# State-space sequence mixing, cross-attention and gated feed-forward decoder layer

A Trainium2 kernel in raw Bass, and a series of changes to it. Each change is traced through the code, then its result is given.

The kernel runs a decoder layer as hand-scheduled engine programs, each with one instruction stream per engine and semaphores as the only order between engines. The mixer normalises 32 token tiles of 128 rows, scans chunk states on VectorE, forms chunk outputs on TensorE in PSUM, and lets ScalarE evacuate them; GpSimd scales the normalised rows and masks the tiles in `TG`. The attention and feed-forward program handles eight blocks of 512 tokens, with attention of block i + 1 interleaved into the feed-forward of block i. It also folds the low bits of the raw weights into a flag, and a separate program guarded by `e.If(needed(e))` recomputes the feed-forward part from `x2d`. Buffers with two slots alternate by index parity, and most reuses wait on a count that the last reader raised.

## The inputs

The reference program's inputs, by name, type and shape:

~~~text
x: float32 [4, 1024, 256]
ctx_1024: float32 [4, 64, 256]
L0_attn_log_A: float32 [256, 64]
L0_attn_B_param: float32 [256, 64]
L0_attn_C_param: float32 [256, 64]
L0_attn_D_param: float32 [256]
L0_attn_log_dt: float32 [256]
L0_attn_ln_gamma: float32 [256]
L0_attn_ln_beta: float32 [256]
L0_attn_W_out: float32 [256, 256]
L0_attn_b_out: float32 [256]
L0_xattn_W_out: float32 [256, 256]
L0_xattn_b_out: float32 [256]
L0_ffn_w1_w: float32 [1024, 256]
L0_ffn_w1_s: float32 [1024]
L0_ffn_w2_w: float32 [1024, 256]
L0_ffn_w2_s: float32 [1024]
L0_ffn_h1_w: float32 [1024, 1024]
L0_ffn_h1_s: float32 [1024]
L0_ffn_h2_w: float32 [1024, 1024]
L0_ffn_h2_s: float32 [1024]
L0_ffn_w3_w: float32 [256, 1024]
L0_ffn_w3_s: float32 [256]
~~~

## The kernel

This version passes the check below. Parts that the changes do not touch are left out, as marked.

~~~python
import numpy as np
import concourse.bass as bass
from concourse import mybir
from contextlib import ExitStack
F32 = mybir.dt.float32
F32R = mybir.dt.float32r
I32 = mybir.dt.int32
ACT = mybir.ActivationFunctionType
ALU = mybir.AluOpType
AX = mybir.AxisListType
P = 128
BATCH, T, DM = 4, 1024, 256
N = 64
L = 64
CH = T // L
BC = BATCH * CH
TOK = BATCH * T
TILES = TOK // P
KEYS, HEADS, HD = 64, 16, 16
HID = 1024
BLK = 512
NBLK = TOK // BLK
TPB = BLK // P
EPS = 1e-5
DH = DM // P
HC = HID // P
OCT = 8
GRP = 16
NGRP = DM // GRP
def mixer_program(nc, ctx, a, t):
    def sb(name, shape, dt=F32):
        return ctx.enter_context(nc.sbuf_tensor(name, shape, dt))
    def sem(name):
        return ctx.enter_context(nc.semaphore(name))
    V = sb("V", [P, DM, BC])
# ... lines 36 to 65 left out
    TG = [ring[:, 1024 * k:1024 * (k + 1)] for k in range(2)]
    EE = [ring[:, 1024 * (2 + k):1024 * (3 + k)] for k in range(2)]
# ... lines 68 to 98 left out
    NW = 3 + HC
    EARLY = 5
    def tg_load(e, g, p):
        e.dma_start(TG[p][0:L, :], bass.AP(t["kr_h"], g * (GRP * L), [[1, L], [1, GRP * L]])).then_inc(T_in[p], 16)
# ... lines 103 to 106 left out
    def _(e):
# ... lines 108 to 113 left out
        for k in range(TILES // 4):
            e.dma_start(xres[:, 4 * k:4 * k + 4, :], xv[k]).then_inc(x_in, 16)
        e.dma_start(edit[N:N + 1, 0, :], a["Dp"].rearrange("(o d) -> o d", o=1)).then_inc(d_in, 16)
        e.wait_ge(coef, 4)
        e.dma_start(alS.rearrange("(h p) n -> p h n", p=P), al2[:, :, 0, :]).then_inc(al_st, 16)
# ... lines 119 to 154 left out
    def _(e):
        e.memset(ident[:, :], 0.0).then_inc(const, 1)
        e.memset(rev[:, :], 0.0).then_inc(const, 1)
        e.memset(ones[:, :], 1.0).then_inc(const, 1)
        e.memset(mhalf[:, :], -0.5).then_inc(const, 1)
        e.iota(esc[:, :], [[0, 1]], base=-L, channel_multiplier=1, allow_small_or_imprecise_dtypes=True).then_inc(const, 1)
        e.wait_ge(const, 5)
        e.affine_select(out=ident[:, :], in_=ident[:, :], compare_op=ALU.not_equal, fill=1.0, base=0,
                        pattern=[[-1, P]], channel_multiplier=1).then_inc(const, 1)
        for h in range(2):
            blk = rev[64 * h:64 * h + 64, 64 * h:64 * h + 64]
            e.wait_ge(const, 6 + h)
            e.affine_select(out=blk, in_=blk, compare_op=ALU.not_equal, fill=1.0, base=-63,
                            pattern=[[1, 64]], channel_multiplier=1).then_inc(const, 1)
        e.wait_ge(const, 8)
        e.dma_start(kr[:, DM * L:DM * L + L], rev[0:1, L:2 * L]).then_inc(kr_pad, 16)
        e.wait_ge(coef_t, 1)
        e.wait_ge(al_st, 16)
        for p in range(2):
            e.memset(EE[p][N:P, :], 0.0).then_inc(ezero, 1)
        def inverse(g):
            e.wait_ge(var_rdy, 2 * g + 2)
            e.tensor_tensor(rs[:, :, bass.ds(4 * g, 4)], sv[:, :, bass.ds(4 * g, 4)], mhalf[:, :, :], ALU.pow).then_inc(powd, 1)
        def gamma(g):
            for j in range(4):
                e.wait_ge(z_rdy, 4 * g + (j + 1))
                e.tensor_tensor(zt[:, j, :], zt[:, j, :], gam[:, :], ALU.mult).then_inc(z_g, 1)
        e.wait_ge(ezero, 2)
        inverse(0)
        e.wait_ge(bc_in, 48)
        with e.Fori(0, TILES // 4 - 1) as g:
            inverse(g + 1)
            gamma(g)
        gamma(TILES // 4 - 1)
        def mask(g, p, turn):
            e.wait_ge(T_in[p], 16 * turn)
            e.sem_inc(step_g, 1)
            v = TG[p][0:L, :].rearrange("p (d t) -> p d t", d=GRP)
            e.affine_select(out=v, in_=v, compare_op=ALU.is_ge, fill=0.0, base=L - 1,
                            pattern=[[0, GRP], [-1, L]], channel_multiplier=-1).then_inc(t_mask, 1)
        with e.Fori(0, NGRP // 2) as it:
            for p in range(2):
                mask(2 * it + p, p, it + 1)
        with e.Fori(0, NBLK // 2) as it:
            for p in range(2):
                e.wait_ge(zb_rdy, 8 * it + 4 * (p + 1))
                for j in range(4):
                    v = zb[p][:, j * DM:(j + 1) * DM]
                    e.tensor_tensor(v, v, bo[:, :], ALU.add).then_inc(zb_b, 1)
    @block.scalar
    def _(e):
# ... lines 206 to 212 left out
        def w_evac(u, dst, src):
            e.wait_ge(w_t, u + 1)
            e.activation(dst, src, ACT.Copy).then_inc(w_ev, 1)
        for u in range(2):
            w_evac(u, t["w1T"][:, :, 512 * u:512 * u + 512].rearrange("p k (c o) -> p c k o", c=4),
# ... lines 218 to 223 left out
        def row_store(u):
            e.wait_ge(k_ev, u + 1)
            e.dma_start(kr[0, u * 2048:(u + 1) * 2048].rearrange("(q m) -> q m", q=4), ksb[0:P:32, u % 4, :]).then_inc(kr_st[u % 4], 16)
        for u in range(8):
            e.wait_ge(k_ps, u + 1)
            if u >= 4:
                e.wait_ge(kr_st[u % 4], 16)
            e.activation(ksb[:, u % 4, :], kps[u % 2], ACT.Copy).then_inc(k_ev, 1)
            if u >= 1:
                row_store(u - 1)
        row_store(7)
        def norm_apply(g):
            e.wait_ge(nm_rdy, g + 1)
            for j in range(4):
                tile = 4 * g + j
                e.wait_ge(zt_free, tile + 1)
                e.activation(zt[:, j, :].unsqueeze(1), xres[:, bass.ds(tile, 1), :], ACT.Identity,
                             bias=ng[:, 1, bass.ds(tile, 1)], scale=rs[:, 1, bass.ds(tile, 1)]).then_inc(z_rdy, 1)
        with e.Fori(0, HC // 2 - 1) as k:
            for q in range(2):
                norm_apply(2 * k + q)
                h1_evac(2 * k + (q + 2), q)
        norm_apply(6)
        norm_apply(7)
        e.wait_ge(const, 8)
        e.wait_ge(g_row, 8)
        def prep(g, p, turn):
            e.wait_ge(A_in[p], 16 * turn)
            e.activation(EE[p][0:L, :], EE[p][0:L, :], ACT.Exp, scale=esc[:, :]).then_inc(e_rdy, 1)
            e.activation(TG[p][N:P, :], Vf[N:P, bass.ds(g * (GRP * L), GRP * L)], ACT.Copy).then_inc(g_cp, 1)
        def turns(it, half, last):
            for q in range(4):
                o = 4 * it + q
                e.wait_ge(y_ps, o + 1)
                e.activation(Vf[64 * half:64 * half + 64, bass.ds(o * 512 - half * (P * BC), 512)], yps[q % 2][0:L, :], ACT.Copy).then_inc(y_out, 1)
                if q % 2 == 1 and not last:
                    prep(2 * it + (2 + q // 2), q // 2, it + 2)
        for k in range(4):
            e.wait_ge(kr_st[k], 32)
        prep(0, 0, 1)
        prep(1, 1, 1)
        half_turns = NGRP // 4
        with e.Fori(0, half_turns) as it:
            turns(it, 0, False)
        with e.Fori(half_turns, 2 * half_turns - 1) as it:
            turns(it, 1, False)
        turns(2 * half_turns - 1, 1, True)
        with e.Fori(0, NBLK // 2) as it:
            for p in range(2):
                for j in range(4):
                    tile = 8 * it + (4 * p + j)
                    if j == 0:
                        e.wait_ge(x1_rdy, 2 * it + p)
                    e.activation(zb[p][:, j * DM:(j + 1) * DM].unsqueeze(1), xres[:, bass.ds(tile, 1), :], ACT.Identity,
                                 bias=ng[:, 0, bass.ds(tile, 1)], scale=rs[:, 0, bass.ds(tile, 1)]).then_inc(zb_rdy, 1)
                e.wait_ge(y_t, 2 * it + (p + 1))
                e.activation(yT[p].rearrange("p (h c t) -> p c h t", h=DH, c=8),
                             pair[p][:, :].rearrange("p (c h t) -> p c h t", c=8, h=DH), ACT.Copy).then_inc(y_tev, 1)
    @block.vector
    def _(e):
        e.wait_ge(exps, 2)
        for h in range(DH):
            for d in range(2):
                e.tensor_scalar(al2[:, h, d, :], natA[:, h, :], dtc[:, 2 + h:3 + h], None, ALU.mult).then_inc(coef, 1)
        e.tensor_tensor(natB, natB, natC, ALU.mult).then_inc(coef, 1)
        e.wait_ge(coef, 5)
        for h in range(DH):
            for d in range(2):
                e.tensor_scalar(w2d[:, h, d, :], natB[:, h, :], dtc[:, 2 + h:3 + h], None, ALU.mult).then_inc(coef, 1)
        e.wait_ge(coef_t, 1)
        e.tensor_copy(V[N:P, :, L - 1:L], wT[N:P, :].unsqueeze(2)).then_inc(g_row, 1)
        e.tensor_copy(edit[N:N + 1, 1, :], wT[N:N + 1, :]).then_inc(d_add, 1)
        def double(k):
            n = 2 ** k
            e.wait_ge(pk_done, k + 2)
            e.wait_ge(g_row, k + 1)
            e.tensor_tensor(V[N:P, :, L - 2 * n:L - n], V[N:P, :, L - n:L],
                            pk[N:P, k, :].unsqueeze(2).to_broadcast([N, DM, n]), ALU.mult).then_inc(g_row, 1)
        def stats(g, q):
            e.wait_ge(aggr, 4 * g)
            for j in range(4):
                e.bn_stats(st[:, j, :], xres[:, bass.ds(4 * g + j, 1), :].rearrange("p a d -> p (a d)")).then_inc(stat, 1)
            e.wait_ge(stat, 4 * g + 4)
            e.sem_inc(step_v, 1)
            for j in range(4):
                e.bn_aggr(mv4[:, q, j, :], st[:, j, :]).then_inc(aggr, 1)
            e.wait_ge(aggr, 4 * g + 4)
            here = bass.ds(4 * g, 4)
            e.tensor_scalar_add(sv[:, 0:1, here], mv4[:, q, :, 1].unsqueeze(1), EPS).then_inc(var_rdy, 1)
            e.wait_ge(var_rdy, 2 * g + 1)
            e.scalar_tensor_tensor(sv[:, 1:2, here], sv[:, 0:1, here], EPS, mv4[:, q, :, 1].unsqueeze(1), ALU.mult, ALU.add).then_inc(var_rdy, 1)
        def shifts(g, q):
            e.wait_ge(powd, g + 1)
            e.scalar_tensor_tensor(ng[:, :, bass.ds(4 * g, 4)], mv4[:, q, :, 0].unsqueeze(1).to_broadcast([P, 2, 4]), -1.0,
                                   rs[:, :, bass.ds(4 * g, 4)], ALU.mult, ALU.mult).then_inc(nm_rdy, 1)
        def to_chunks(g):
            for j in range(4):
                tile = 4 * g + j
                e.wait_ge(z_g, tile + 1)
                e.tensor_tensor(V[0:L, :, bass.ds(8 * g + 2 * j, 1)], zt[0:64, j, :].unsqueeze(2), bet[0:64, :].unsqueeze(2), ALU.add)
                e.tensor_tensor(V[0:L, :, bass.ds(8 * g + (2 * j + 1), 1)], zt[64:P, j, :].unsqueeze(2), bet[64:P, :].unsqueeze(2), ALU.add).then_inc(zt_free, 1)
# ... lines 325 to 330 left out
        e.wait_ge(d_add, 1)
        e.wait_ge(g_row, 7)
        first = V[N:N + 1, :, L - 1]
        e.tensor_tensor(first, first, edit[N:N + 1, 0, :], ALU.add).then_inc(d_add, 1)
        e.memset(zt[:, 0, 0:1], 0.0).then_inc(zt_free, 4)
        e.wait_ge(bc_in, 48)
        e.wait_ge(zt_free, 4)
        stats(1, 1)
        shifts(0, 0)
        with e.Fori(0, TILES // 8 - 1) as k:
            for q in range(2):
                stats(2 * k + (q + 2), q)
                shifts(2 * k + (q + 1), 1 - q)
                to_chunks(2 * k + q)
        shifts(7, 1)
        to_chunks(6)
        to_chunks(7)
        e.wait_ge(k_ps, 8)
        e.tensor_copy(first, edit[N:N + 1, 1, :]).then_inc(g_row, 1)
        e.wait_ge(zt_free, TILES + 4)
        for k in range(2):
            e.memset(dec[0:N, k, :], 0.0).then_inc(dec0, 1)
        for k in range(2):
            e.memset(hps[k][0:N, :], 0.0).then_inc(h_scan, 1)
        e.wait_ge(dec0, 2)
        e.memset(dec[N:P, 0, 0:1], 0.0).then_inc(x1_rdy, 1)
        with e.Fori(0, DM // OCT // 4) as it:
            for q in range(4):
                o = 4 * it + q
                dv = dec[0:N, q % 2, :].rearrange("p (d b c) -> p d b c", d=OCT, b=BATCH)[:, :, :, 1:CH]
                e.wait_ge(h_scan, o + 1)
                e.tensor_copy(dv, a64[:, bass.ds(OCT * 4 * it + OCT * q, OCT)].unsqueeze(2).unsqueeze(3).to_broadcast([N, OCT, BATCH, CH - 1])).then_inc(dec_rdy, 1)
                e.wait_ge(dec_rdy, o + 1)
                e.wait_ge(h_ps, o + 1)
                if q % 2 == 0:
                    e.wait_ge(g_cp, 2 * it + (q // 2 + 1))
                e.tensor_tensor_scan(Vf[N:P, bass.ds(2048 * it + 512 * q, 512)], dec[0:N, q % 2, :], hps[q % 2][0:N, :], 0.0,
                                     ALU.mult, ALU.add).then_inc(h_scan, 1)
        with e.Fori(0, NBLK // 2) as it:
            for p in range(2):
# ... lines 371 to 377 left out
    def _(e):
# ... lines 379 to 389 left out
        for u in range(EARLY):
# ... lines 391 to 393 left out
            w_transposes(u, wps[u % 2], [stage[:, u % 2, n * P:(n + 1) * P] for n in range(4 if u == 2 else 8)])
        e.wait_ge(g_row, 7)
        e.wait_ge(d_add, 2)
        for u in range(8):
            if u >= 2:
                e.wait_ge(k_ev, u - 1)
            for q in range(4):
                c = u * 32 + q * 8
                ins = e.matmul(kps[u % 2][32 * q:32 * q + 32, :], ones[N:P, 0:32], Vf[N:P, c * L:(c + 8) * L], start=True, stop=True)
            ins.then_inc(k_ps, 1)
        with e.Fori(0, HC // 2 - 1) as k:
            for q in range(2):
# ... lines 406 to 408 left out
        e.wait_ge(zt_free, TILES + 4)
        e.wait_ge(ezero, 2)
        def states(o8, q, first_wait):
            e.wait_ge(*first_wait)
# ... lines 413 to 418 left out
        def outputs(o8, q):
# ... lines 420 to 424 left out
            ins.then_inc(y_ps, 1)
        def turn(it, last):
            for q in range(4):
                if not (last and q == 3):
# ... lines 429 to 431 left out
                if q % 2 == 0:
                    e.wait_ge(t_mask, 2 * it + (q // 2 + 1))
                    e.wait_ge(g_cp, 2 * it + (q // 2 + 1))
                e.wait_ge(h_scan, 4 * it + (q + 3))
                if not (isinstance(it, int) and 4 * it + q < 2):
                    e.wait_ge(y_out, 4 * it + (q - 1))
# ... lines 438 to 444 left out
        def y_transposes(i):
            if i >= 2:
                e.wait_ge(y_tev, i - 1)
            for c in range(8):
                ins = e.transpose(pair[i % 2][:, c * P:(c + 1) * P], V[:, 0:P, 8 * i + c], rev[:, :])
            ins.then_inc(y_t, 1)
        def project(i):
            e.wait_ge(y_tev, i + 1)
            if i >= 2:
                e.wait_ge(x1a, i - 1)
# ... lines 455 to 466 left out
def attention_ffn_program(nc, ctx, a, t):
    def sb(name, shape, dt=F32):
        return ctx.enter_context(nc.sbuf_tensor(name, shape, dt))
    def sem(name):
        return ctx.enter_context(nc.semaphore(name))
# ... lines 472 to 496 left out
    most = sb("most", [P, 1], I32)
    warm = sb("warm", [P, 2])
    bit_row = bits[0:1, :]
    pair, ident, scl = t["pair"], t["ident"], t["scl"]
    x1d, x2d = t["x1d"], t["x2d"]
    w1T, h1T, h2T = t["w1T"], t["h1T"], t["h2T"]
    stage = [vb[:, :, :].rearrange("p a t -> p (a t)"), sg[:, :, :].rearrange("p a t -> p (a t)")]
    context = xr[0:KEYS, :].rearrange("p (b d) -> p b d", b=BATCH)
    t_ps = [pair[3][:, 512 * k:512 * (k + 1)] for k in range(2)]
    h_ps = [pair[k // 2][:, 512 * (k % 2):512 * (k % 2) + 512] for k in range(4)]
    sc1, sc2, sch, sc3 = scl[:, 0:8], scl[:, 8:16], (scl[:, 16:24], scl[:, 24:32]), scl[:, 32:34]
    w_in = [sem("pw_in0"), sem("pw_in1")]
    names = ("pw_t", "pw_ev", "c_in", "xbo_in", "mk", "pc_t", "k_rdy", "v_rdy2", "vb0", "keys_in",
             "stat2", "aggr2", "var_rdy", "rstd", "nat_rdy", "nat_t", "x1b", "sc_ps", "mx", "sub", "exped", "summed", "rcp", "p_rdy",
             "p_t", "t_ev", "av", "wo_ps", "x2a", "x2_rdy", "z_hi", "z_lo", "mm", "sg_rdy", "v_rdy", "hi", "lo", "o_ev", "o_t", "fin1", "fin",
             "x1_in", "v_in", "xr_in", "x2_st", "out_st", "step_v2", "step_s2", "raw_in", "checked", "folded", "col_st", "row_in", "flagged", "warm", "step_g2")
    S = {n: sem(n) for n in names}
    def blk_rows(d, i):
        return d.rearrange("(k j p) d -> k p j d", j=TPB, p=P)[bass.ds(i, 1)].rearrange("a p j d -> (a p) j d")
    w2v = a["w2"].rearrange("(u c p) k -> u p c k", c=4, p=P)
    w3v = a["w3"].rearrange("(u p) k -> u p k", p=P)
    h2v = a["h2"].rearrange("(u p) k -> u p k", p=P)
    xwv = a["xW"].rearrange("(c p) k -> p c k", p=P)
    NW = 5 + HC
    UNITS_AT = [4, 6, 8, 10, 13]
    raw_wide = [a[n].rearrange("(i p) k -> i p k", p=P) for n in ("h1", "h2")]
    raw_narrow = [a["w1"].rearrange("(i p) k -> i p k", p=P), a["w2"].rearrange("(i p) k -> i p k", p=P),
                  a["w3"].rearrange("(i r) (q k) -> i (r q) k", i=NBLK, q=4)]
    sg_flat = sg[:, :, :].rearrange("p a t -> p (a t)")
    CHECK = [10, 11, 12]
    TURN = [2, 5, 8, 11]
    SCORES_AT = [1, 3, 6]
    VALUES_AT = [6, 12]
    block = ctx.enter_context(nc.Block())
    @block.sync
    def _(e):
# ... lines 533 to 545 left out
        def attn_loads(j):
            e.wait_ge(S["x2_st"], 16 * j)
            e.sem_inc(S["step_s2"], 1)
            e.wait_ge(S["nat_rdy"], 8 * j)
            e.dma_start(x1t[:, :].rearrange("p (j d) -> p j d", j=TPB), blk_rows(x1d, j)).then_inc(S["x1_in"], 16)
            e.wait_ge(S["av"], 2 * j)
            seq = j // (T // BLK)
            for d in range(2):
                e.dma_start(vblk[KEYS * d:KEYS * (d + 1), :], a["ctx"][bass.ds(seq, 1)].rearrange("a s d -> (a s) d")).then_inc(S["v_in"], 16)
        def x2_store(j):
            e.wait_ge(S["x2_rdy"], j + 1)
            e.dma_start(blk_rows(x2d, j), x1t[:, :].rearrange("p (j d) -> p j d", j=TPB)).then_inc(S["x2_st"], 16)
        def res_load(i):
            e.wait_ge(S["x2_st"], 16 * i + 16)
            e.wait_ge(S["out_st"], 16 * i)
            e.dma_start(xr[:, :].rearrange("p (j d) -> p j d", j=TPB), blk_rows(x2d, i)).then_inc(S["xr_in"], 16)
        def raw_loads(i):
            for k, src in enumerate(raw_wide):
                e.wait_ge(*((S["v_rdy"], 8 * i + 8) if k == 0 else (S["checked"], 12 * i + 5)))
                e.dma_start(sg_flat, src[bass.ds(i, 1)].rearrange("a p k -> (a p) k")).then_inc(S["raw_in"], 16)
            e.wait_ge(S["checked"], 12 * i + 9)
            for k, src in enumerate(raw_narrow):
                e.dma_start(sg_flat[:, k * DM:(k + 1) * DM], src[bass.ds(i, 1)].rearrange("a p k -> (a p) k")).then_inc(S["raw_in"], 16)
        def out_store(i):
            e.wait_ge(S["fin"], i + 1)
            e.dma_start(blk_rows(a["out"].rearrange("b t d -> (b t) d"), i), xr[:, :].rearrange("p (j d) -> p j d", j=TPB)).then_inc(S["out_st"], 16)
        attn_loads(0)
        e.dma_start(xbo[:, :], a["xb"].partition_broadcast(P)).then_inc(S["xbo_in"], 16)
# ... lines 574 to 588 left out
        raw_loads(NBLK - 1)
        e.wait_ge(S["folded"], 2)
        e.dma_start(t["flag_col"], most[:, :]).then_inc(S["col_st"], 16)
        e.wait_ge(S["col_st"], 16)
        e.dma_start(bit_row, t["flag_col"].rearrange("p o -> o p")).then_inc(S["row_in"], 16)
        out_store(NBLK - 1)
        e.wait_ge(S["out_st"], 16 * NBLK)
    @block.gpsimd
    def _(e):
# ... lines 598 to 610 left out
                v = x1t[:, m * DM:(m + 1) * DM]
                e.tensor_tensor(v, v, xbo[:, :], ALU.add).then_inc(S["x1b"], 1)
        def keys(j):
            e.wait_ge(S["sc_ps"], 4 * j)
            for h in range(DH):
                src = keysT[:, bass.ds(j % NBLK // (T // BLK) * (DH * KEYS) + h * KEYS, KEYS)].unsqueeze(1).to_broadcast([P, 8, KEYS])
                e.tensor_tensor(kblk[:, h * BLK:(h + 1) * BLK].rearrange("p (g k) -> p g k", g=8), src,
                                hmask[:, :].unsqueeze(2).to_broadcast([P, 8, KEYS]), ALU.mult).then_inc(S["k_rdy"], 1)
        def values_clear(j):
            e.wait_ge(S["v_in"], 32 * j + 32)
            for d in range(2):
                e.wait_ge(S["v_rdy2"], 2 * j + d)
                e.sem_inc(S["step_g2"], 1)
                heads = vblk[KEYS * d:KEYS * (d + 1), :].rearrange("p (r g d) -> p r g d", g=2, d=HD)
                e.memset(heads[:, :, 1 - d, :], 0.0).then_inc(S["v_rdy2"], 1)
            e.wait_ge(S["v_rdy2"], 2 * j + 2)
        def body(i, attn):
            if attn:
                rstd(2 * i + 2)
            for m in range(HC - 2):
                e.wait_ge(S["hi"], 24 * i + (m + 1))
                e.tensor_tensor(h1[1][:, m, :], vb[:, m % 2, :], h1[0][:, m, :], ALU.subtract).then_inc(S["lo"], 1)
            if attn:
                values_clear(i + 1)
                out_bias(i + 1)
# ... lines 636 to 649 left out
    def _(e):
        def w_evac(u, dst, src):
            e.wait_ge(S["pw_t"], u + 1)
            e.activation(dst, src, ACT.Copy).then_inc(S["pw_ev"], 1)
        def unit_evac(u):
            src = pair[u % 2][:, :]
            if u < 2:
                w_evac(u, w2T[:, :, 512 * u:512 * u + 512].rearrange("p k (c o) -> p c k o", c=4), src.rearrange("p (c k o) -> p c k o", c=4, k=DH))
            elif u < NW - 1:
                dst = w3T[:, :, P * (u - 2):P * (u - 1)] if u < 4 else h2T[:, :, P * (u - 4):P * (u - 3)]
                w_evac(u, dst, src.rearrange("p (k o) -> p k o", k=HC))
            else:
                w_evac(u, xwoT[:, :, :].rearrange("p k (c o) -> p c k o", c=2), src[:, 0:512].rearrange("p (c k o) -> p c k o", c=2, k=DH))
        def table(function, n):
            e.wait_ge(S["warm"], n)
            e.activation(warm[:, 1:2], warm[:, 0:1], function).then_inc(S["warm"], 1)
        def q_evac(j):
            e.wait_ge(S["nat_t"], 2 * j + 1)
            e.activation(qa[:, :, :].rearrange("p a t -> p (a t)"), pair[3][:, :], ACT.Copy).then_inc(S["t_ev"], 1)
        def exp(j, u, n):
            table(ACT.Exp, n)
            e.wait_ge(S["sub"], 4 * j + (u + 1))
            e.activation(prob[:, :, :], prob[:, :, :], ACT.Exp, scale=HD ** -0.5).then_inc(S["exped"], 1)
        def turn_evac(j, u):
# ... lines 674 to 677 left out
            e.activation(pT[:, :, first:first + 2 * P].rearrange("p r (b t) -> p b r t", b=2),
                         pair[3][:, :].rearrange("p (b r t) -> p b r t", b=2, r=4), ACT.Copy).then_inc(S["t_ev"], 1)
        def av_evac(j, h):
            e.wait_ge(S["av"], 2 * j + (h + 1))
            e.activation(qa[:, h, :], t_ps[h], ACT.Copy).then_inc(S["t_ev"], 1)
        def z_evac(j):
            e.wait_ge(S["nat_t"], 2 * j + 2)
            e.activation(zT[0][:, :], pair[3][:, :], ACT.Copy).then_inc(S["z_hi"], 1)
        def gated(i, attn):
            for m in range(HC + 1):
# ... lines 688 to 693 left out
                if m > 0:
                    e.wait_ge(S["v_rdy"], 8 * i + m)
                    e.activation(h1[0][:, m - 1, :], vb[:, (m - 1) % 2, :], ACT.Copy).then_inc(S["hi"], 1)
        def hidden(i, s):
            dst = h2 if s < HC else h1
# ... lines 699 to 704 left out
        def out_evac(i, m):
            e.wait_ge(S["mm"], 26 * i + (25 + m))
            e.wait_ge(S["checked"], 12 * i + 13)
            e.activation(sg[:, m, :], h_ps[m], ACT.Copy, scale=sc3[:, m:m + 1]).then_inc(S["o_ev"], 1)
        def body(i, attn):
            j = i + 1
# ... lines 711 to 716 left out
            for s in range(2 * HC):
                hidden(i, s)
                if attn and s in TURN:
                    u = TURN.index(s)
                    turn_evac(j, u)
                    if u < 3:
                        exp(j, u + 1, turns + (2 * u + 3))
                        table(ACT.Gelu, turns + (2 * u + 4))
                if attn and s in VALUES_AT:
                    av_evac(j, VALUES_AT.index(s))
            out_evac(i, 0)
            if attn:
                z_evac(j)
            out_evac(i, 1)
        e.wait_ge(S["pc_t"], 1)
        e.activation(keysT[:, :], pair[3][:, 0:BATCH * DH * KEYS], ACT.Copy).then_inc(S["keys_in"], 1)
        for u in range(UNITS_AT[0]):
            unit_evac(u)
        q_evac(0)
        e.wait_ge(S["vb0"], 1)
        for u in range(4):
            for w in range(UNITS_AT[u], UNITS_AT[u + 1]):
                unit_evac(w)
            exp(0, u, u)
            turn_evac(0, u)
            if u % 2 == 1:
                av_evac(0, u // 2)
        z_evac(0)
        with e.Fori(0, NBLK - 1) as i:
            body(i, True)
        body(NBLK - 1, False)
    @block.vector
    def _(e):
        e.memset(bits[:, :], 0).then_inc(S["checked"], 1)
        e.memset(warm[:, :], 0.0).then_inc(S["vb0"], 1)
        def stats(n):
            for m in range(TPB):
                e.bn_stats(st[:, m, :], x1t[:, m * DM:(m + 1) * DM]).then_inc(S["stat2"], 1)
            e.wait_ge(S["stat2"], 4 * n + 4)
            e.wait_ge(S["nat_rdy"], 4 * n)
            e.sem_inc(S["step_v2"], 1)
            for m in range(TPB):
                e.bn_aggr(mv[:, m, :], st[:, m, :]).then_inc(S["aggr2"], 1)
            e.wait_ge(S["aggr2"], 4 * n + 4)
            e.tensor_scalar_add(ve, mv[:, :, 1], EPS).then_inc(S["var_rdy"], 1)
        def normed(n):
            e.wait_ge(S["rstd"], n + 1)
            e.wait_ge(S["nat_t"], n)
            for m in range(TPB):
                e.tensor_scalar(nat[:, m, :], x1t[:, m * DM:(m + 1) * DM], mv[:, m, 0:1], rs[:, m:m + 1], ALU.subtract, ALU.mult).then_inc(S["nat_rdy"], 1)
# ... lines 767 to 772 left out
        def maxima(j, u):
            e.wait_ge(S["sc_ps"], 4 * j + (u + 1))
            e.tensor_reduce(red[:, 0, :, :], s4, AX.X, ALU.max).then_inc(S["mx"], 1)
        def shifted(j, u):
            e.wait_ge(S["mx"], 4 * j + (u + 1))
            if u > 0:
                e.wait_ge(S["p_t"], 4 * j + u)
            e.tensor_tensor(p4, s4, spread(0), ALU.subtract).then_inc(S["sub"], 1)
        def normalised(j, u):
            e.wait_ge(S["exped"], 4 * j + (u + 1))
            e.tensor_reduce(red[:, 1, :, :], p4, AX.X, ALU.add).then_inc(S["summed"], 1)
            e.wait_ge(S["summed"], 4 * j + (u + 1))
            e.reciprocal(red[:, 2, :, :], red[:, 1, :, :]).then_inc(S["rcp"], 1)
            e.wait_ge(S["rcp"], 4 * j + (u + 1))
            e.tensor_tensor(p4, p4, spread(2), ALU.mult).then_inc(S["p_rdy"], 1)
        def residual(j):
            e.wait_ge(S["wo_ps"], j + 1)
            e.wait_ge(S["x1b"], 4 * j + 4)
            e.tensor_tensor(x1t[:, :], pair[3][:, :], x1t[:, :], ALU.add).then_inc(S["x2_rdy"], 1)
            e.wait_ge(S["x2_rdy"], j + 1)
# ... lines 793 to 795 left out
        def low(i, n, dst):
            e.wait_ge(S["hi"], 24 * i + (n + 1))
            e.tensor_tensor(dst[1][:, n % HC, :], vb[:, n % 2, :], dst[0][:, n % HC, :], ALU.subtract).then_inc(S["lo"], 1)
        def checked(i, k):
            e.wait_ge(S["raw_in"], 80 * i + (16, 32, 80)[k])
            raw = sg_flat.bitcast(I32)
            folds = ((0, 512, 512), (0, 256, 256), (0, P, P)) if k < 2 else ((0, DM, DM), (0, 2 * DM, DM), (0, P, P))
            for n, (to, other, width) in enumerate(folds):
                e.wait_ge(S["checked"], 12 * i + (4 * k + n + 1))
                e.tensor_tensor(raw[:, to:to + width], raw[:, to:to + width], raw[:, other:other + width], ALU.bitwise_or).then_inc(S["checked"], 1)
            e.wait_ge(S["checked"], 12 * i + (4 * k + 4))
            e.tensor_tensor(bits[:, :], bits[:, :], raw[:, 0:P], ALU.bitwise_or).then_inc(S["checked"], 1)
        def body(i, attn):
            j = i + 1
            if attn:
                e.wait_ge(S["x1_in"], 16 * j + 16)
                stats(2 * j)
            for m in range(HC):
# ... lines 814 to 843 left out
            else:
                e.wait_ge(S["checked"], 12 * NBLK + 1)
                e.tensor_scalar(bits[:, :], bits[:, :], 0xFFF, None, ALU.bitwise_and).then_inc(S["folded"], 1)
                e.wait_ge(S["folded"], 1)
                e.tensor_reduce(most[:, :], bits[:, :], AX.X, ALU.max).then_inc(S["folded"], 1)
                e.wait_ge(S["row_in"], 16)
                e.tensor_reduce(t["flag"][:, :], bit_row, AX.X, ALU.max).then_inc(S["flagged"], 1)
            e.wait_ge(S["o_t"], i + 1)
            e.wait_ge(S["xr_in"], 16 * i + 16)
            e.tensor_tensor(xr[:, :], pair[2][:, :], xr[:, :], ALU.add).then_inc(S["fin"], 1)
        e.wait_ge(S["x1_in"], 16)
        stats(0)
        normed(0)
        maxima(0, 0)
        for u in range(4):
            shifted(0, u)
            if u < 3:
                maxima(0, u + 1)
            normalised(0, u)
        residual(0)
        stats(1)
        normed(1)
        z_lo(0)
        with e.Fori(0, NBLK - 1) as i:
            body(i, True)
        body(NBLK - 1, False)
    @block.tensor
    def _(e):
        e.wait_ge(S["c_in"], 16)
        for b in range(BATCH):
            for h in range(DH):
                c = (DH * b + h) * KEYS
                ins = e.transpose(pair[3][:, c:c + KEYS], context[:, b, h * P:(h + 1) * P], ident[0:KEYS, 0:KEYS])
        ins.then_inc(S["pc_t"], 1)
        def unit_turn(u):
            e.wait_ge(w_in[u % 2], 16 * (u // 2 + 1))
            if u >= 2:
                e.wait_ge(S["pw_ev"], u - 1)
            for n in range(HC if u < NW - 1 else 4):
                ins = e.transpose(pair[u % 2][:, n * P:(n + 1) * P], stage[u % 2][:, n * P:(n + 1) * P], ident[:, :])
            ins.then_inc(S["pw_t"], 1)
# ... lines 885 to 890 left out
        def turn_q(j):
            e.wait_ge(S["z_lo"], j)
            turn_nat(2 * j)
# ... lines 894 to 896 left out
        def scores(j, u):
            if u == 0:
                e.wait_ge(S["t_ev"], 7 * j + 1)
                e.wait_ge(S["k_rdy"], 2 * j + 2)
                if not isinstance(j, int):
                    e.wait_ge(S["fin"], j - 1)
            else:
                e.wait_ge(S["sub"], 4 * j + u)
            h = u // 2
            for b in range(2):
                tile = 2 * (u % 2) + b
                ins = e.matmul(pair[2][:, b * BLK:(b + 1) * BLK], qa[:, h, tile * P:(tile + 1) * P], kblk[:, h * BLK:(h + 1) * BLK], start=True, stop=True)
            ins.then_inc(S["sc_ps"], 1)
        def turn_p(j, u):
            e.wait_ge(S["p_rdy"], 4 * j + (u + 1))
            e.wait_ge(S["t_ev"], 7 * j + (1 + u + u // 2))
            for b in range(2):
                for r in range(4):
                    ins = e.transpose(pair[3][:, b * BLK + r * P:b * BLK + (r + 1) * P], prob[:, b, r * P:(r + 1) * P], ident[:, :])
            ins.then_inc(S["p_t"], 1)
        def values(j, h):
            if h == 0:
                e.wait_ge(S["v_rdy2"], 2 * j + 2)
            e.wait_ge(S["t_ev"], 7 * j + (3 if h == 0 else 6))
            for r in range(4):
                c = (4 * h + r) * 32
                ins = e.matmul(t_ps[h][32 * r:32 * r + 32, :], vblk[:, c:c + 32], pT[:, r, :], start=True, stop=True)
            ins.then_inc(S["av"], 1)
# ... lines 925 to 951 left out
        def hidden(i, s):
# ... lines 953 to 958 left out
            product(i, s, h1T if s < HC else h2T, h1 if s < HC else h2, h_ps[s % 4])
        def last(i, m):
            e.wait_ge(S["hi"], 24 * i + (21 + m))
            product(i, 16 + m, w3T, h1, h_ps[m])
# ... lines 963 to 968 left out
        def body(i, attn):
# ... lines 970 to 976 left out
            for s in range(2 * HC):
# ... lines 978 to 980 left out
                if attn and s in SCORES_AT:
                    scores(j, SCORES_AT.index(s) + 1)
                if attn and s in VALUES_AT:
                    values(j, VALUES_AT.index(s))
                if attn and s == 13:
                    project(j)
            last(i, 0)
            if attn:
                turn_z(j)
            last(i, 1)
            turn_out(i)
        for u in range(UNITS_AT[0]):
            unit_turn(u)
        e.wait_ge(S["keys_in"], 1)
        turn_q(0)
        scores(0, 0)
        for u in range(4):
            for w in range(UNITS_AT[u], UNITS_AT[u + 1]):
                unit_turn(w)
            if u < 3:
                scores(0, u + 1)
            turn_p(0, u)
            if u % 2 == 1:
                values(0, u // 2)
        e.wait_ge(S["pw_ev"], NW)
        project(0)
        turn_z(0)
        with e.Fori(0, NBLK - 1) as i:
            body(i, True)
        body(NBLK - 1, False)
def exact_weights_program(nc, ctx, a, t):
    def sb(name, shape, dt=F32):
        return ctx.enter_context(nc.sbuf_tensor(name, shape, dt))
    def sem(name):
        return ctx.enter_context(nc.semaphore(name))
# ... lines 1016 to 1041 left out
    NARROW, WIDE = (("w1", 0), ("w2", 2), ("w3", 4)), (("h1", 6), ("h2", 6 + HC))
# ... lines 1043 to 1046 left out
    def _(e):
        with e.If(needed(e)):
            for n, base in NARROW:
                for u in range(2):
                    if base > 0:
                        e.wait_ge(w_t, base + u - 1)
                    dst = stage[u][:, :].rearrange("p (c k) -> p c k", c=4) if n != "w3" else stage[u][:, :]
                    e.dma_start(dst, natural[n][u]).then_inc(w_in[u], 16)
            for n, base in WIDE:
                with e.Fori(0, HC // 2) as k:
                    for q in range(2):
                        e.wait_ge(w_t, 2 * k + (base + q - 1))
                        e.dma_start(stage[q][:, :], natural[n][bass.ds(2 * k + q, 1)].rearrange("a p k -> (a p) k")).then_inc(w_in[q], 16)
            with e.Fori(0, NBLK) as i:
                e.wait_ge(out_st, 16 * i)
                e.dma_start(xt3, rows(t["x2d"], i)).then_inc(x_in, 16)
                e.wait_ge(fin, i + 1)
                e.dma_start(rows(a["out"].rearrange("b t d -> (b t) d"), i), xt3).then_inc(out_st, 16)
            e.wait_ge(out_st, 16 * NBLK)
    @block.gpsimd
    def _(e):
        with e.If(needed(e)):
            e.memset(mh, -0.5).then_inc(half, 1)
            e.wait_ge(half, 1)
            with e.Fori(0, NBLK) as i:
                e.wait_ge(var_rdy, i + 1)
                e.tensor_tensor(rs, ve, mh, ALU.pow).then_inc(rstd, 1)
    @block.scalar
    def _(e):
        with e.If(needed(e)):
            for n, base in NARROW:
                for u in range(2):
                    e.wait_ge(w_t, base + u + 1)
                    if n == "w3":
                        e.activation(turned[n][:, :, P * u:P * (u + 1)], pair[u][:, :].rearrange("p (k o) -> p k o", k=HC), ACT.Copy).then_inc(w_ev, 1)
                    else:
                        e.activation(turned[n][:, :, 512 * u:512 * u + 512].rearrange("p k (c o) -> p c k o", c=4),
                                     pair[u][:, :].rearrange("p (c k o) -> p c k o", c=4, k=DH), ACT.Copy).then_inc(w_ev, 1)
            for n, base in WIDE:
                with e.Fori(0, HC // 2) as k:
                    for q in range(2):
                        e.wait_ge(w_t, 2 * k + (base + q + 1))
                        e.activation(turned[n][:, :, bass.ds(2 * P * k + P * q, P)], pair[q][:, :].rearrange("p (k o) -> p k o", k=HC), ACT.Copy).then_inc(w_ev, 1)
            with e.Fori(0, NBLK) as i:
                e.wait_ge(nat_t, i + 1)
                e.activation(zT[:, :], pair[3][:, :], ACT.Copy).then_inc(z_rdy, 1)
                for m in range(HC):
                    e.wait_ge(mm, 26 * i + (m + 1))
                    e.wait_ge(gate_rdy, 8 * i + max(m - 1, 0))
                    e.activation(sg[:, m % 2, :], pair[m % 2][:, 0:512], ACT.Silu, scale=sc1[:, m:m + 1]).then_inc(sg_rdy, 1)
                for s in range(2 * HC):
                    m = s % HC
                    e.wait_ge(mm, 26 * i + (HC + s + 1))
                    e.activation((hb if s < HC else ha)[:, m, :], h_ps[s % 4], ACT.Gelu, scale=sch[s // HC][:, m:m + 1]).then_inc(act_rdy, 1)
                for m in range(DH):
                    e.wait_ge(mm, 26 * i + (25 + m))
                    e.activation(sg[:, m, :], h_ps[m], ACT.Copy, scale=sc3[:, m:m + 1]).then_inc(o_ev, 1)
    @block.vector
    def _(e):
        with e.If(needed(e)):
            with e.Fori(0, NBLK) as i:
                e.wait_ge(x_in, 16 * i + 16)
                for m in range(TPB):
                    e.bn_stats(st[:, m, :], xt[:, m * DM:(m + 1) * DM]).then_inc(stat, 1)
                e.wait_ge(stat, 4 * i + 4)
                e.sem_inc(step_v, 1)
                for m in range(TPB):
                    e.bn_aggr(mv[:, m, :], st[:, m, :]).then_inc(aggr, 1)
                e.wait_ge(aggr, 4 * i + 4)
                e.tensor_scalar_add(ve, mv[:, :, 1], EPS).then_inc(var_rdy, 1)
                e.wait_ge(rstd, i + 1)
                for m in range(TPB):
                    e.tensor_scalar(nat[:, m, :], xt[:, m * DM:(m + 1) * DM], mv[:, m, 0:1], rs[:, m:m + 1], ALU.subtract, ALU.mult).then_inc(nat_rdy, 1)
                for m in range(HC):
                    e.wait_ge(sg_rdy, 8 * i + (m + 1))
                    e.scalar_tensor_tensor(ha[:, m, :], pair[m % 2][:, 512:1024], sc2[:, m:m + 1], sg[:, m % 2, :], ALU.mult, ALU.mult).then_inc(gate_rdy, 1)
                e.wait_ge(o_t, i + 1)
                e.tensor_tensor(xt[:, :], pair[1][:, :], xt[:, :], ALU.add).then_inc(fin, 1)
# ... lines 1125 to 1182 left out
def decoder_layer(nc, a):
    with ExitStack() as ctx:
        t = {}
        t["ident"] = ctx.enter_context(nc.sbuf_tensor("ident", [P, P], F32))
        t["scl"] = ctx.enter_context(nc.sbuf_tensor("scl", [P, 4 * HC + DH], F32))
        t["pair"] = [ctx.enter_context(nc.psum_tensor(f"pair{k}", [P, 1024], F32)) for k in range(4)]
        t["flag"] = ctx.enter_context(nc.sbuf_tensor("flag", [1, 1], I32))
        kr_h = nc.dram_tensor("kernel_rows", [1, DM * L + L], F32, kind="Internal")
        al_h = nc.dram_tensor("alpha_rows", [DM, N], F32, kind="Internal")
        t["kr_h"], t["kr"], t["alS_h"], t["alS"] = kr_h, kr_h.ap(), al_h, al_h.ap()
        t["flag_col"] = nc.dram_tensor("flag_column", [P, 1], I32, kind="Internal").ap()
        t["x1d"] = nc.dram_tensor("x1_rows", [TOK, DM], F32, kind="Internal").ap()
        t["x2d"] = nc.dram_tensor("x2_rows", [TOK, DM], F32, kind="Internal").ap()
        with ExitStack() as shared:
            t["w1T"] = shared.enter_context(nc.sbuf_tensor("w1T", [P, DH, HID], F32R))
            t["h1T"] = shared.enter_context(nc.sbuf_tensor("h1T", [P, HC, HID], F32R))
            t["h2T"] = shared.enter_context(nc.sbuf_tensor("h2T", [P, HC, HID], F32R))
# ... lines 1200 to 1205 left out
_NAMES = {"x": "x", "ctx_1024": "ctx", "L0_attn_log_A": "logA", "L0_attn_B_param": "Bp", "L0_attn_C_param": "Cp",
# ... lines 1207 to 1210 left out
def kernel(**inputs):
# ... lines 1212 to 1215 left out
    for name, short in _NAMES.items():
        v = np.ascontiguousarray(inputs[name])
        arrays[f"in_{short}"] = v
        aps[short] = nc.dram_tensor(f"in_{short}", v.shape, mybir.dt.from_np(v.dtype), kind="ExternalInput").ap()
    aps["out"] = nc.dram_tensor("out", (BATCH, T, DM), F32, kind="ExternalOutput").ap()
# ... lines 1221 to 1224 left out
~~~

## The check

Each version is built for the chip and then run in the instruction-level simulator with its race detector on. The run must end, and the outputs must be finite and agree with the reference within bounds. A version can fail by a data race (a PSUM bank conflict among them), a semaphore race, a deadlock, NaN or inf, wrong values, a read of memory that it has not written, or a refusal by the build. The simulator fills memory that was never written with NaN and refuses most reads of bytes that still belong to an earlier tile.

## Change 1, to the kernel above

~~~diff
--- before.py
+++ after.py
@@ -509,7 +509,7 @@
     names = ("pw_t", "pw_ev", "c_in", "xbo_in", "mk", "pc_t", "k_rdy", "v_rdy2", "vb0", "keys_in",
              "stat2", "aggr2", "var_rdy", "rstd", "nat_rdy", "nat_t", "x1b", "sc_ps", "mx", "sub", "exped", "summed", "rcp", "p_rdy",
              "p_t", "t_ev", "av", "wo_ps", "x2a", "x2_rdy", "z_hi", "z_lo", "mm", "sg_rdy", "v_rdy", "hi", "lo", "o_ev", "o_t", "fin1", "fin",
-             "x1_in", "v_in", "xr_in", "x2_st", "out_st", "step_v2", "step_s2", "raw_in", "checked", "folded", "col_st", "row_in", "flagged", "warm", "step_g2")
+             "x1_in", "v_in", "xr_in", "x2_st", "out_st", "step_v2", "step_s2", "raw_in", "checked", "folded", "col_st", "row_in", "flagged", "warm")
     S = {n: sem(n) for n in names}
     def blk_rows(d, i):
         return d.rearrange("(k j p) d -> k p j d", j=TPB, p=P)[bass.ds(i, 1)].rearrange("a p j d -> (a p) j d")
@@ -620,7 +620,6 @@
             e.wait_ge(S["v_in"], 32 * j + 32)
             for d in range(2):
                 e.wait_ge(S["v_rdy2"], 2 * j + d)
-                e.sem_inc(S["step_g2"], 1)
                 heads = vblk[KEYS * d:KEYS * (d + 1), :].rearrange("p (r g d) -> p r g d", g=2, d=HD)
                 e.memset(heads[:, :, 1 - d, :], 0.0).then_inc(S["v_rdy2"], 1)
             e.wait_ge(S["v_rdy2"], 2 * j + 2)
~~~

The change removes the semaphore `step_g2` and the `sem_inc` on it that stood in `values_clear` between the wait on `v_rdy2` and the `memset` of `vblk`. Two things are to be checked: whether each `memset` of `vblk` is still ordered after the `v_in` loads it overwrites, and whether the waits and increments of `v_rdy2` remain free of a semaphore race when no instruction separates them.

`attn_loads(j)` fills `vblk` with two `dma_start` calls, each adding 16 to `v_in`, so block j ends at 32*j + 32. `values_clear` opens with a wait for exactly that count, in front of both memsets on the GpSimd queue. Increments of a later block cannot stand in for missing ones. The loads of block j + 1 wait for `av` at 2*j + 2, and `values(j, 0)` raises `av` only after waiting for `v_rdy2` at 2*j + 2, which needs these memsets. So both halves of `vblk` have landed before either is cleared.

Each `memset` adds 1 to `v_rdy2`, and the waits around them ask for 2*j, 2*j + 1 and finally 2*j + 2. For j = 0 the first passes at 0. The clear of partitions 0 to 63 makes the count 1, which releases the clear of partitions 64 to 127, and the closing wait holds the queue until 2. One increment is outstanding at a time, so every wait names one definite memset. The deleted `sem_inc` raised another counter; each wait now stands directly before its memset.

Verdict: it passes the check.

Result: the version passed the check.

## Change 2, to the kernel above

This one passes the check and is taken as given; a later change starts from it.

~~~diff
--- before.py
+++ after.py
@@ -270,15 +270,15 @@
         turns(2 * half_turns - 1, 1, True)
         with e.Fori(0, NBLK // 2) as it:
             for p in range(2):
+                e.wait_ge(y_t, 2 * it + (p + 1))
+                e.activation(yT[p].rearrange("p (h c t) -> p c h t", h=DH, c=8),
+                             pair[p][:, :].rearrange("p (c h t) -> p c h t", c=8, h=DH), ACT.Copy).then_inc(y_tev, 1)
                 for j in range(4):
                     tile = 8 * it + (4 * p + j)
                     if j == 0:
                         e.wait_ge(x1_rdy, 2 * it + p)
                     e.activation(zb[p][:, j * DM:(j + 1) * DM].unsqueeze(1), xres[:, bass.ds(tile, 1), :], ACT.Identity,
                                  bias=ng[:, 0, bass.ds(tile, 1)], scale=rs[:, 0, bass.ds(tile, 1)]).then_inc(zb_rdy, 1)
-                e.wait_ge(y_t, 2 * it + (p + 1))
-                e.activation(yT[p].rearrange("p (h c t) -> p c h t", h=DH, c=8),
-                             pair[p][:, :].rearrange("p (c h t) -> p c h t", c=8, h=DH), ACT.Copy).then_inc(y_tev, 1)
     @block.vector
     def _(e):
         e.wait_ge(exps, 2)
@@ -735,9 +735,10 @@
         q_evac(0)
         e.wait_ge(S["vb0"], 1)
         for u in range(4):
-            for w in range(UNITS_AT[u], UNITS_AT[u + 1]):
+            unit_evac(UNITS_AT[u])
+            exp(0, u, u)
+            for w in range(UNITS_AT[u] + 1, UNITS_AT[u + 1]):
                 unit_evac(w)
-            exp(0, u, u)
             turn_evac(0, u)
             if u % 2 == 1:
                 av_evac(0, u // 2)
~~~

## Change 3, on top of change 2

~~~diff
--- before.py
+++ after.py
@@ -247,21 +247,25 @@
         norm_apply(7)
         e.wait_ge(const, 8)
         e.wait_ge(g_row, 8)
-        def prep(g, p, turn):
+        def decays(p, turn):
             e.wait_ge(A_in[p], 16 * turn)
             e.activation(EE[p][0:L, :], EE[p][0:L, :], ACT.Exp, scale=esc[:, :]).then_inc(e_rdy, 1)
+        def entries(g, p):
             e.activation(TG[p][N:P, :], Vf[N:P, bass.ds(g * (GRP * L), GRP * L)], ACT.Copy).then_inc(g_cp, 1)
         def turns(it, half, last):
             for q in range(4):
                 o = 4 * it + q
                 e.wait_ge(y_ps, o + 1)
                 e.activation(Vf[64 * half:64 * half + 64, bass.ds(o * 512 - half * (P * BC), 512)], yps[q % 2][0:L, :], ACT.Copy).then_inc(y_out, 1)
-                if q % 2 == 1 and not last:
-                    prep(2 * it + (2 + q // 2), q // 2, it + 2)
+                if q % 2 == 0 and not last:
+                    decays(q // 2, it + 2)
+                elif not last:
+                    entries(2 * it + (2 + q // 2), q // 2)
         for k in range(4):
             e.wait_ge(kr_st[k], 32)
-        prep(0, 0, 1)
-        prep(1, 1, 1)
+        for p in range(2):
+            decays(p, 1)
+            entries(p, p)
         half_turns = NGRP // 4
         with e.Fori(0, half_turns) as it:
             turns(it, 0, False)
@@ -279,6 +283,9 @@
                         e.wait_ge(x1_rdy, 2 * it + p)
                     e.activation(zb[p][:, j * DM:(j + 1) * DM].unsqueeze(1), xres[:, bass.ds(tile, 1), :], ACT.Identity,
                                  bias=ng[:, 0, bass.ds(tile, 1)], scale=rs[:, 0, bass.ds(tile, 1)]).then_inc(zb_rdy, 1)
+                e.wait_ge(y_t, 2 * it + (p + 1))
+                e.activation(yT[p].rearrange("p (h c t) -> p c h t", h=DH, c=8),
+                             pair[p][:, :].rearrange("p (c h t) -> p c h t", c=8, h=DH), ACT.Copy).then_inc(y_tev, 1)
     @block.vector
     def _(e):
         e.wait_ge(exps, 2)
@@ -343,15 +350,15 @@
                 shifts(2 * k + (q + 1), 1 - q)
                 to_chunks(2 * k + q)
         shifts(7, 1)
+        e.wait_ge(k_ps, 8)
+        e.tensor_copy(first, edit[N:N + 1, 1, :]).then_inc(g_row, 1)
+        for k in range(2):
+            e.memset(hps[k][0:N, :], 0.0).then_inc(h_scan, 1)
         to_chunks(6)
         to_chunks(7)
-        e.wait_ge(k_ps, 8)
-        e.tensor_copy(first, edit[N:N + 1, 1, :]).then_inc(g_row, 1)
         e.wait_ge(zt_free, TILES + 4)
         for k in range(2):
-            e.memset(dec[0:N, k, :], 0.0).then_inc(dec0, 1)
-        for k in range(2):
-            e.memset(hps[k][0:N, :], 0.0).then_inc(h_scan, 1)
+            e.memset(dec[0:N, k, :].rearrange("p (b c) -> p b c", c=CH)[:, :, 0], 0.0).then_inc(dec0, 1)
         e.wait_ge(dec0, 2)
         e.memset(dec[N:P, 0, 0:1], 0.0).then_inc(x1_rdy, 1)
         with e.Fori(0, DM // OCT // 4) as it:
@@ -858,9 +865,9 @@
         maxima(0, 0)
         for u in range(4):
             shifted(0, u)
+            normalised(0, u)
             if u < 3:
                 maxima(0, u + 1)
-            normalised(0, u)
         residual(0)
         stats(1)
         normed(1)
@@ -996,10 +1003,11 @@
         turn_q(0)
         scores(0, 0)
         for u in range(4):
-            for w in range(UNITS_AT[u], UNITS_AT[u + 1]):
-                unit_turn(w)
+            unit_turn(UNITS_AT[u])
             if u < 3:
                 scores(0, u + 1)
+            for w in range(UNITS_AT[u] + 1, UNITS_AT[u + 1]):
+                unit_turn(w)
             turn_p(0, u)
             if u % 2 == 1:
                 values(0, u // 2)
~~~

The change splits `prep` into `decays` and `entries`, adds a `yT` copy after the `zb` activations, moves the `first` copy and `hps` memsets earlier, narrows the `dec` memset and reorders the attention prologue. Two things are to be checked: whether the increments of `y_tev` per block match the counts `y_transposes` and `project` await, and whether `decays` can wait on `A_in[p]` at even `q` without a cycle.

In the version it starts from, the loop over `p` already copies `pair[p]` into `yT[p]` ahead of the four `zb` activations. The added lines issue the same copy again behind them, so each block adds 2 to `y_tev`. In block 0 both copies wait for `y_t` at 1, which the first has already seen. Between them stand a wait for `x1_rdy` at 0 and four activations that raise `zb_rdy`; nothing there waits for `y_tev`. The second copy therefore rewrites all of `yT[0]` without an order on the first write's completion.

While `pair[0]` is unchanged both write the same values in FIFO order, so this overwrite alone changes no byte; `y_transposes(2)`, though, may refill `pair[0]` once `y_tev` is 1. The count would harm a chip: `project(1)` waits for `y_tev` at 2, which block 0 now reaches before `yT[1]` is written. That is met later, since the second increment comes from the copy that already races.

`decays` at q = 0 stands behind a `y_out` increment to 4*it + 1, and TensorE's waits at q = 1 and q = 2 ask for 4*it and 4*it + 1.

Verdict: it fails with a data race.

Result: the version failed with a data race.

~~~text
RaceCondition: Single-core race (core 0)
WRITE(ring) without proper synchronization with prior op WRITE(ring) which is Activation instruction #133, but this WRITE is only synchronized with Activation instructions through #132.
Prior Instruction I-809 : ACT Activation wait:S[y_t]>=R[Activation_tmp_806] out=[dt.float32@ring_set:[[4096, 128], [64, 8], [512, 2], [1, 64]]] in=[dt.float32@pair0_set:[[1024, 128], [1, 1024]], 0, 1, 0] func=ActivationFunctionType.Copy  update:S[y_tev]++1
Current Instruction I-872 : ACT Activation wait:S[y_t]>=R[Activation_tmp_806] out=[dt.float32@ring_set:[[4096, 128], [64, 8], [512, 2], [1, 64]]] in=[dt.float32@pair0_set:[[1024, 128], [1, 1024]], 0, 1, 0] func=ActivationFunctionType.Copy  update:S[y_tev]++1
~~~

## Change 4, to the kernel above

~~~diff
--- before.py
+++ after.py
@@ -179,13 +179,13 @@
             for j in range(4):
                 e.wait_ge(z_rdy, 4 * g + (j + 1))
                 e.tensor_tensor(zt[:, j, :], zt[:, j, :], gam[:, :], ALU.mult).then_inc(z_g, 1)
-        e.wait_ge(ezero, 2)
         inverse(0)
         e.wait_ge(bc_in, 48)
         with e.Fori(0, TILES // 4 - 1) as g:
             inverse(g + 1)
             gamma(g)
         gamma(TILES // 4 - 1)
+        e.wait_ge(ezero, 2)
         def mask(g, p, turn):
             e.wait_ge(T_in[p], 16 * turn)
             e.sem_inc(step_g, 1)
@@ -258,8 +258,8 @@
                 e.activation(Vf[64 * half:64 * half + 64, bass.ds(o * 512 - half * (P * BC), 512)], yps[q % 2][0:L, :], ACT.Copy).then_inc(y_out, 1)
                 if q % 2 == 1 and not last:
                     prep(2 * it + (2 + q // 2), q // 2, it + 2)
-        for k in range(4):
-            e.wait_ge(kr_st[k], 32)
+        e.wait_ge(kr_st[0], 64)
+        e.wait_ge(kr_st[1], 64)
         prep(0, 0, 1)
         prep(1, 1, 1)
         half_turns = NGRP // 4
~~~

The change moves the GpSimd wait on `ezero` from before `inverse(0)` to after the last `gamma`, and replaces the four waits for 32 on `kr_st` by waits for 64 on `kr_st[0]` and `kr_st[1]`. Two things are to be checked: whether `inverse` and `gamma` touch no bytes that the `EE` memsets write, and whether the `row_store` increments satisfy the new waits and these cover all eight stores.

The memsets of `EE[p][N:P, :]` write `ring` on partitions 64 to 127. `inverse(0)` comes next and writes `rs` on all 128 partitions, so the bytes differ but the partitions overlap. The Trainium skill's GPSIMD page states that consecutive Pool instructions are no barrier between Q7 cores. The simulator deals shares from an instruction's first partition: in the memset core 0 writes 64 to 79, while in `inverse(0)` core 4 does. Core 4 has no share of the 64-partition memset and can start while core 0 still writes. The wait left between them, `e.wait_ge(var_rdy, 2 * g + 2)`, counts VectorE's `stats`, which does not wait for `ezero`. Two cores can thus write the same 16 partitions unsynchronised.

`row_store` adds 16 to `kr_st[u % 4]` for u = 0 to 7, so each of the four semaphores ends at 32. The wait for 64 on `kr_st[0]` can never pass, a second fault. ScalarE reaches it only after `norm_apply(7)`, and `norm_apply(0)` already needs `nm_rdy`, hence `powd` from `inverse(0)`. The race comes first.

Verdict: it fails with a data race.

Result: the version failed with a data race.

~~~text
RaceCondition: Serialization hazard (Pool instruction with Q7 core 0 writing SBUF partitions 64-79 then Pool instruction with Q7 core 4 writing SBUF partitions 64-79): the earlier instruction is Pool instruction #16 and engine Pool is only synchronized with Pool instructions through #13 when the current instruction issues; two Q7 cores both reading, or both writing, the same 16 SBUF partitions at the same time can corrupt data and hang the Pool engine (seen on trn2 hardware). Make the Pool engine wait for the earlier instruction's completion before it issues the current one.
Earlier instruction:
I-253 :  PL Memset out=[dt.float32@ring_set+265216:[[4096, 64], [1, 1024]]] mode=Const constant=0  update:S[ezero]++1
Current instruction:
[cut]
~~~
